# Splitting the one-hot embedding tables into high and low parts during start-up: the residual subtraction, its operands, and the scratch use of the Gram PSUM banks

A Trainium2 kernel in raw Bass, reviewed for correctness before it was run.

## The reference

~~~python
import numpy as np
import jax
import jax.numpy as jnp
def _softmax(x, axis=-1):
    return jax.nn.softmax(x, axis=axis)
def _gelu(x):
    return jax.nn.gelu(x, approximate=True)
def _silu(x):
    return jax.nn.silu(x)
def _sigmoid(x):
    return jax.nn.sigmoid(x)
def _layernorm(x, axis=-1, eps=1e-05):
    m = jnp.mean(x, axis=axis, keepdims=True)
    v = jnp.var(x, axis=axis, keepdims=True)
    return (x - m) / jnp.sqrt(v + eps)
def _scatter_add(tgt, idx, src, axis=0):
    return tgt.at[idx].add(src)
def _segment_sum(src, seg, n):
    return jax.ops.segment_sum(src, seg, n)
kernel_name = 'mk_dlrm_tower_d1_rec_r8_f699b3'
def setup_inputs(seed: int=0):
    np.random.seed(seed)
    _w = jnp.asarray
    def _rec_inputs():
        import jax
        import jax.numpy as jnp
        _tk = jax.random.key(seed)
        dense_ctx = jax.random.normal(jax.random.fold_in(_tk, 190), (2048, 16), jnp.float32)
        ids = jnp.stack([jax.random.randint(jax.random.fold_in(_tk, 200 + f), (2048,), 0, v, jnp.int32) for f, v in enumerate([125000, 12500, 12500, 1000, 12500, 1000, 12500, 1000, 1000, 12500, 1250, 1000, 12500, 1000, 1000, 1000, 1250, 12500, 1250, 12500, 12500, 1250, 1000, 1000, 1000, 1000, 1000])], axis=1)
        tbl_0 = 0.05 * jax.random.normal(jax.random.fold_in(_tk, 500 + 0), (125000, 128), jnp.float32)
        tbl_1 = 0.05 * jax.random.normal(jax.random.fold_in(_tk, 500 + 1), (12500, 128), jnp.float32)
        tbl_2 = 0.05 * jax.random.normal(jax.random.fold_in(_tk, 500 + 2), (12500, 128), jnp.float32)
        tbl_3 = 0.05 * jax.random.normal(jax.random.fold_in(_tk, 500 + 3), (1000, 128), jnp.float32)
        tbl_4 = 0.05 * jax.random.normal(jax.random.fold_in(_tk, 500 + 4), (12500, 128), jnp.float32)
        tbl_5 = 0.05 * jax.random.normal(jax.random.fold_in(_tk, 500 + 5), (1000, 128), jnp.float32)
        tbl_6 = 0.05 * jax.random.normal(jax.random.fold_in(_tk, 500 + 6), (12500, 128), jnp.float32)
        tbl_7 = 0.05 * jax.random.normal(jax.random.fold_in(_tk, 500 + 7), (1000, 128), jnp.float32)
        tbl_8 = 0.05 * jax.random.normal(jax.random.fold_in(_tk, 500 + 8), (1000, 128), jnp.float32)
        tbl_9 = 0.05 * jax.random.normal(jax.random.fold_in(_tk, 500 + 9), (12500, 128), jnp.float32)
        tbl_10 = 0.05 * jax.random.normal(jax.random.fold_in(_tk, 500 + 10), (1250, 128), jnp.float32)
        tbl_11 = 0.05 * jax.random.normal(jax.random.fold_in(_tk, 500 + 11), (1000, 128), jnp.float32)
        tbl_12 = 0.05 * jax.random.normal(jax.random.fold_in(_tk, 500 + 12), (12500, 128), jnp.float32)
        tbl_13 = 0.05 * jax.random.normal(jax.random.fold_in(_tk, 500 + 13), (1000, 128), jnp.float32)
        tbl_14 = 0.05 * jax.random.normal(jax.random.fold_in(_tk, 500 + 14), (1000, 128), jnp.float32)
        tbl_15 = 0.05 * jax.random.normal(jax.random.fold_in(_tk, 500 + 15), (1000, 128), jnp.float32)
        tbl_16 = 0.05 * jax.random.normal(jax.random.fold_in(_tk, 500 + 16), (1250, 128), jnp.float32)
        tbl_17 = 0.05 * jax.random.normal(jax.random.fold_in(_tk, 500 + 17), (12500, 128), jnp.float32)
        tbl_18 = 0.05 * jax.random.normal(jax.random.fold_in(_tk, 500 + 18), (1250, 128), jnp.float32)
        tbl_19 = 0.05 * jax.random.normal(jax.random.fold_in(_tk, 500 + 19), (12500, 128), jnp.float32)
        tbl_20 = 0.05 * jax.random.normal(jax.random.fold_in(_tk, 500 + 20), (12500, 128), jnp.float32)
        tbl_21 = 0.05 * jax.random.normal(jax.random.fold_in(_tk, 500 + 21), (1250, 128), jnp.float32)
        tbl_22 = 0.05 * jax.random.normal(jax.random.fold_in(_tk, 500 + 22), (1000, 128), jnp.float32)
        tbl_23 = 0.05 * jax.random.normal(jax.random.fold_in(_tk, 500 + 23), (1000, 128), jnp.float32)
        tbl_24 = 0.05 * jax.random.normal(jax.random.fold_in(_tk, 500 + 24), (1000, 128), jnp.float32)
        tbl_25 = 0.05 * jax.random.normal(jax.random.fold_in(_tk, 500 + 25), (1000, 128), jnp.float32)
        tbl_26 = 0.05 * jax.random.normal(jax.random.fold_in(_tk, 500 + 26), (1000, 128), jnp.float32)
        _rk = jax.random.fold_in(_tk, 7)
        W_top1 = 0.0521996 * jax.random.normal(jax.random.fold_in(_tk, 801), (367, 512), jnp.float32)
        W_top2 = 0.0441942 * jax.random.normal(jax.random.fold_in(_tk, 802), (512, 256), jnp.float32)
        W_top3 = 0.0625 * jax.random.normal(jax.random.fold_in(_tk, 803), (256, 1), jnp.float32)
        b_top1 = jnp.zeros((512,), jnp.float32)
        b_top2 = jnp.zeros((256,), jnp.float32)
        return (dense_ctx, ids, tbl_0, tbl_1, tbl_2, tbl_3, tbl_4, tbl_5, tbl_6, tbl_7, tbl_8, tbl_9, tbl_10, tbl_11, tbl_12, tbl_13, tbl_14, tbl_15, tbl_16, tbl_17, tbl_18, tbl_19, tbl_20, tbl_21, tbl_22, tbl_23, tbl_24, tbl_25, tbl_26, W_top1, b_top1, W_top2, b_top2, W_top3)
    dense_ctx, ids, tbl_0, tbl_1, tbl_2, tbl_3, tbl_4, tbl_5, tbl_6, tbl_7, tbl_8, tbl_9, tbl_10, tbl_11, tbl_12, tbl_13, tbl_14, tbl_15, tbl_16, tbl_17, tbl_18, tbl_19, tbl_20, tbl_21, tbl_22, tbl_23, tbl_24, tbl_25, tbl_26, W_top1, b_top1, W_top2, b_top2, W_top3 = _rec_inputs()
    def _L0_rec_setup():
        import jax, jax.numpy as jnp
        import numpy as np
        NUM_FEATURES = 27
        EMBED_DIM = 128
        BATCH = 4096
        key = jax.random.key(seed)
        inputs = jax.random.normal(key, (BATCH, NUM_FEATURES, EMBED_DIM), dtype=jnp.float32)
        return {'inputs': inputs}
    _L0_rec_all = _L0_rec_setup()
    _L0_rec_in = {k: v for k, v in _L0_rec_all.items() if k in ()}
    del _L0_rec_all
    return {'dense_ctx': dense_ctx, 'ids': ids, 'tbl_0': tbl_0, 'tbl_1': tbl_1, 'tbl_2': tbl_2, 'tbl_3': tbl_3, 'tbl_4': tbl_4, 'tbl_5': tbl_5, 'tbl_6': tbl_6, 'tbl_7': tbl_7, 'tbl_8': tbl_8, 'tbl_9': tbl_9, 'tbl_10': tbl_10, 'tbl_11': tbl_11, 'tbl_12': tbl_12, 'tbl_13': tbl_13, 'tbl_14': tbl_14, 'tbl_15': tbl_15, 'tbl_16': tbl_16, 'tbl_17': tbl_17, 'tbl_18': tbl_18, 'tbl_19': tbl_19, 'tbl_20': tbl_20, 'tbl_21': tbl_21, 'tbl_22': tbl_22, 'tbl_23': tbl_23, 'tbl_24': tbl_24, 'tbl_25': tbl_25, 'tbl_26': tbl_26, 'W_top1': W_top1, 'b_top1': b_top1, 'W_top2': W_top2, 'b_top2': b_top2, 'W_top3': W_top3}
def reference(dense_ctx, ids, tbl_0, tbl_1, tbl_2, tbl_3, tbl_4, tbl_5, tbl_6, tbl_7, tbl_8, tbl_9, tbl_10, tbl_11, tbl_12, tbl_13, tbl_14, tbl_15, tbl_16, tbl_17, tbl_18, tbl_19, tbl_20, tbl_21, tbl_22, tbl_23, tbl_24, tbl_25, tbl_26, W_top1, b_top1, W_top2, b_top2, W_top3):
    import jax
    import jax.numpy as jnp
    def _L0_rec_ref(inputs):
        import jax, jax.numpy as jnp
        import numpy as np
        NUM_FEATURES = 27
        EMBED_DIM = 128
        BATCH = 4096
        interactions = jnp.einsum('bnd,bmd->bnm', inputs, inputs)
        n = inputs.shape[1]
        i, j = jnp.triu_indices(n, k=1)
        return interactions[:, i, j]
    e = jnp.stack([tbl_0[ids[:, 0]], tbl_1[ids[:, 1]], tbl_2[ids[:, 2]], tbl_3[ids[:, 3]], tbl_4[ids[:, 4]], tbl_5[ids[:, 5]], tbl_6[ids[:, 6]], tbl_7[ids[:, 7]], tbl_8[ids[:, 8]], tbl_9[ids[:, 9]], tbl_10[ids[:, 10]], tbl_11[ids[:, 11]], tbl_12[ids[:, 12]], tbl_13[ids[:, 13]], tbl_14[ids[:, 14]], tbl_15[ids[:, 15]], tbl_16[ids[:, 16]], tbl_17[ids[:, 17]], tbl_18[ids[:, 18]], tbl_19[ids[:, 19]], tbl_20[ids[:, 20]], tbl_21[ids[:, 21]], tbl_22[ids[:, 22]], tbl_23[ids[:, 23]], tbl_24[ids[:, 24]], tbl_25[ids[:, 25]], tbl_26[ids[:, 26]]], axis=1)
    z = _L0_rec_ref(e)
    z = z.reshape(z.shape[0], -1)
    h = jnp.concatenate([z, dense_ctx], axis=1)
    h = jnp.maximum(h @ W_top1 + b_top1, 0.0)
    h = jnp.maximum(h @ W_top2 + b_top2, 0.0)
    y = h @ W_top3
    return y
_drawn_inputs = setup_inputs
def setup_inputs(seed=0):
    import zlib
    import numpy as np
    out = dict(_drawn_inputs(seed))
    spreads = {'b_top1': (0.0, 0.1), 'b_top2': (0.0, 0.1)}
    factors = {}
    for name, (base, spread) in spreads.items():
        noise = np.random.default_rng([zlib.crc32(name.encode()), seed]).standard_normal(out[name].shape)
        drawn = base * np.exp(spread * noise) if base else spread * noise
        out[name] = jnp.asarray(drawn.astype(out[name].dtype))
    for name, factor in factors.items():
        out[name] = (out[name] * factor).astype(out[name].dtype)
    return out
~~~

## The kernel before

This version passed the check below.

~~~python
from contextlib import ExitStack
import numpy as np
import concourse.bass as bass
from concourse import mybir
F32 = mybir.dt.float32
F32R = mybir.dt.float32r
I32 = mybir.dt.int32
ALU = mybir.AluOpType
ACT = mybir.ActivationFunctionType
P = 128
BATCH = 2048
NF = 27
DIM = 128
DENSE = 16
HID1, HID2 = 512, 256
M1, M2 = HID1 // P, HID2 // P
TILES = 2
PAIR = TILES * P
PAIRS = BATCH // PAIR
LAST = PAIRS - 1
VOCAB_ONEHOT = 1000
ROWS = 125
ROWS_PER = VOCAB_ONEHOT // ROWS
ONEHOT = [3, 5, 7, 8, 11, 13, 14, 15, 22, 23, 26]
GATHERED = [f for f in range(NF) if f not in ONEHOT]
NG, NO = len(GATHERED), len(ONEHOT)
SLOT_FEATURE = GATHERED + ONEHOT
ONEHOT_RING = 3
SETS = [list(range(NO // 2)), list(range(NO // 2, NO))]
HELD = max(len(features) for features in SETS)
LOOKUPS = [(0, 0, 2), (1, 0, 1), (1, 1, 2), (0, 2, 2), (1, 3, 2), (0, 4, 2), (1, 5, 2), (0, 6, 2), (1, 7, 1)]
IDS_SLOTS = 5
EMB_BANKS = 3
TURNS_A_BANK = 4
TURN_BANKS = -(-NG // TURNS_A_BANK)
def list_lookups():
    out, pieces = [], 0
    for group, p0, pairs in LOOKUPS:
        for k in SETS[group]:
            out.append((p0, k, p0, pairs, pieces))
            pieces += pairs
    return out
LOOKUP_LIST = list_lookups()
def cycle_lookups(p):
    return [i for i, lookup in enumerate(LOOKUP_LIST) if lookup[0] == p]
def turns_ahead(p, at):
    banks = [(t, n) for t in range(TILES if p == 0 else 1) for n in range(TURN_BANKS)]
    n = at - (len(cycle_lookups(p)) - len(banks))
    return banks[n:n + 1] if n >= 0 else []
def list_banks():
    out = []
    for p in range(PAIRS):
        for at, i in enumerate(cycle_lookups(p)):
            out += [("turn", p * TILES + t, n) for t, n in turns_ahead(p, at)]
            out.append(("look", i))
        if p > 0:
            out += [("turn", p * TILES + 1, n) for n in range(TURN_BANKS)]
    return out
BANK_LIST = list_banks()
BANK_INDEX = {bank: i for i, bank in enumerate(BANK_LIST)}
HALVES, ABREAST = 2, 2
QUARTERS = HALVES * ABREAST
GROUPS = P // QUARTERS
GRAM_COLS = ABREAST * NF
HALF_ROWS = P // HALVES
GRAM_PART = HALF_ROWS + GRAM_COLS
GROUPS_A_BANK = 8
GRAM_BANKS = 2
TILE_GRAMS = GROUPS // GROUPS_A_BANK
PAIR_GRAMS = TILES * TILE_GRAMS
RUN = TILES * GROUPS
SHIFTS = 14
FIRSTS = NF - 1
STEP_FIRSTS = (9, 9, 8)
STEPS = len(STEP_FIRSTS)
DENSE_PART = 0
DENSE_AT = 32
STORE_ROWS = 32
PAD = STORE_ROWS - NF
DRAM_ROWS = NF + 2 * PAD
MLP_CHUNKS = M1 + TILES
LAST_CHUNKS = M1 + 1
STAGES = 4
NQ = P
QUAD = 1
DENSE_COLUMN = (STEPS - 1) * P + DENSE_PART
def product_place(first, shift):
    step = min(first // STEP_FIRSTS[0], STEPS - 1)
    place = (shift - 1) * STEP_FIRSTS[step] + first - step * STEP_FIRSTS[0]
    if step == STEPS - 1:
        place += DENSE
    return step, place
def folded_pairs():
    seen, out = set(), []
    for first in range(FIRSTS):
        for shift in range(1, SHIFTS + 1):
            row, other = divmod(first * NF + first + shift, NF)
            pair = frozenset((row, other))
            if pair in seen:
                continue
            seen.add(pair)
            step, place = product_place(first, shift)
            slot = row if place >= row else row - NF
            out.append((step * P + place - slot, slot, other))
    assert len(out) == NF * (NF - 1) // 2
    return out
def build(nc, dense_t, ids_rows, ids_onehot, gathered_tables, onehot_tables, w1, w2, w3, b1, b2, out):
    with ExitStack() as ctx:
        def sb(name, shape, dt=F32):
            return ctx.enter_context(nc.sbuf_tensor(name, shape, dt))
        def sem(name):
            return ctx.enter_context(nc.semaphore(name))
        def bank(name):
            return ctx.enter_context(nc.psum_tensor(name, [P, 512], F32))
        idx = sb("idx", [P, PAIRS, TILES * NG], I32)
        ids_b = sb("ids_b", [P, IDS_SLOTS, TILES * PAIR], I32)
        rows = sb("rows", [P, TILES, NG, DIM])
        emb = sb("emb", [P, TILES, P, NF])
        gram = sb("gram", [P, ABREAST, NF, RUN])
        z = sb("z", [P, STEPS, PAIR])
        table_hi = sb("table_hi", [P, NO, ROWS_PER, DIM], F32R)
        table_lo = sb("table_lo", [P, NO, ROWS_PER, DIM], F32R)
        onehot = sb("onehot", [P, ONEHOT_RING, ROWS_PER * PAIR], F32R)
        ident = sb("ident", [P, P])
        w1_sb = sb("w1_sb", [P, STEPS, HID1])
        w2_sb = sb("w2_sb", [P, M1, HID2])
        columns = sb("columns", [P, M2 + M1 + M2])
        w3_sb = columns[:, 0:M2]
        b1_sb = columns[:, M2:M2 + M1]
        b2_sb = columns[:, M2 + M1:]
        rows23 = sb("rows23", [P, 2, HID2])
        b2_row, w3_row = rows23[:, 0, :], rows23[:, 1, :]
        dense = sb("dense", [P, 2, PAIR])
        held = sb("held", [P, HELD, PAIR])
        h1 = sb("h1", [P, M1, PAIR])
        y = sb("y", [P, 2, TILES])
        last_row = dense[0:1, 0, 0:P]
        row_id_i = z[:, STEPS - 1, 0:ROWS_PER].bitcast(I32)
        products = nc.dram_tensor("products", (2, DRAM_ROWS, NF, QUARTERS, RUN), F32)
        last_products = nc.dram_tensor("last_products", (TILES, DRAM_ROWS, NF, QUARTERS, GROUPS), F32)
        part = ROWS_PER * DIM
        gram_flat = gram[:, :, :, :].rearrange("p s j g -> p (s j g)")
        stages = [gram_flat[0:ROWS, k * part:(k + 1) * part] for k in range(STAGES - 1)]
        stages.append(h1[0:ROWS, :, :].rearrange("p m b -> p (m b)"))
        first_ids_i = rows23[0:NO, :, :].rearrange("k p b -> k (p b)").bitcast(I32)
        first_ids = table_lo[0:NO, NO - 1, 0:2 * PAIR // DIM, :].rearrange("k j d -> k (j d)")
        picks = sb("picks", [NO, NO], F32R)
        emb_ps = [bank(f"emb_ps{i}") for i in range(EMB_BANKS)]
        gram_ps = [bank(f"gram_ps{i}") for i in range(GRAM_BANKS)]
        mlp_ps = [bank(f"mlp_ps{i}") for i in range(2)]
        row_id = bank("row_id")
        spread_ps = mlp_ps
        rows_ps = spread_ps[(NO - 2) % len(spread_ps)]
        row_ps = emb_ps[0][0:1, 0:P]
        HALF_TABLE = part // GRAM_BANKS
        idx_loaded = [sem(f"idx_loaded{i}") for i in range(2)]
        ids_first = sem("ids_first")
        ids_first_f = sem("ids_first_f")
        picks_placed = sem("picks_placed")
        ids_spread = sem("ids_spread")
        ids_loaded = [sem(f"ids_loaded{i}") for i in range(IDS_SLOTS)]
        table_loaded = [sem(f"table_loaded{i}") for i in range(NO)]
        weights_loaded = sem("weights_loaded")
        dense_loaded = [sem(f"dense_loaded{i}") for i in range(2)]
        dense_placed = sem("dense_placed")
        held_taken = sem("held_taken")
        held_placed = sem("held_placed")
        gathered = [[sem(f"gathered{t}_{i}") for i in range(TURN_BANKS)] for t in range(TILES)]
        ident_steps = sem("ident_steps")
        table_rounded = sem("table_rounded")
        table_shown = sem("table_shown")
        table_split = sem("table_split")
        numbered = sem("numbered")
        onehot_ready = sem("onehot_ready")
        onehot_read = sem("onehot_read")
        turned = sem("turned")
        emb_taken = sem("emb_taken")
        gram_full = sem("gram_full")
        gram_taken = sem("gram_taken")
        products_out = sem("products_out")
        z_loaded = sem("z_loaded")
        last_z_loaded = [sem(f"last_z_loaded{t}") for t in range(TILES)]
        last_products_out = [sem(f"last_products_out{t}") for t in range(TILES)]
        mlp_full = sem("mlp_full")
        mlp_taken = sem("mlp_taken")
        columns_loaded = sem("columns_loaded")
        rows_spread = sem("rows_spread")
        rows_placed = sem("rows_placed")
        biased = sem("biased")
        scored = sem("scored")
        row_turned = sem("row_turned")
        row_taken = sem("row_taken")
        y_stored = [sem(f"y_stored{i}") for i in range(2)]
        Z_LOADS = STEPS
        TABLE_PARTS = ((0, 120), (120, ROWS))
        def step_places(step):
            first = DENSE if step == STEPS - 1 else 0
            return first, first + STEP_FIRSTS[step] * SHIFTS
        def stored_rows(q):
            half, s = divmod(q, ABREAST)
            row = half * HALF_ROWS + s * NF
            pad = PAD if q == QUARTERS - 1 else 0
            return row - pad, row - pad + STORE_ROWS, PAD - pad
        def turn_bank(n):
            return n * TURNS_A_BANK, min(TURNS_A_BANK, NG - n * TURNS_A_BANK)
        def turns_before(p, t, n=0):
            return (p * TILES + t) * TURN_BANKS + n
        def pieces_by(i):
            return LOOKUP_LIST[i][4] + LOOKUP_LIST[i][3]
        def tile_end(p, t):
            last = BANK_INDEX[("turn", p * TILES + t, TURN_BANKS - 1)]
            looks = [BANK_INDEX[("look", i)] for i, lookup in enumerate(LOOKUP_LIST) if lookup[0] == p]
            return max([last] + looks) + 1
        def store_position(engine, t, q):
            row, end, to = stored_rows(q)
            engine.dma_start(last_products[t, to:to + STORE_ROWS, :, q, :],
                             gram[row:end, q % ABREAST, :, t * GROUPS:(t + 1) * GROUPS]
                             ).then_inc(last_products_out[t], 16)
        block = ctx.enter_context(nc.Block())
        @block.sync
        def _(sp):
            def load_ids(i):
                _, k, p0, pairs, _ = LOOKUP_LIST[i]
                if i - NO >= IDS_SLOTS:
                    sp.wait_ge(onehot_ready, pieces_by(i - IDS_SLOTS))
                slot = (i - NO) % IDS_SLOTS
                width = pairs * PAIR
                sp.dma_start(ids_b[:, slot, 0:width], ids_onehot[k:k + 1, p0 * PAIR:p0 * PAIR + width]
                             .rearrange("k b -> (k b)").partition_broadcast(P)).then_inc(ids_loaded[slot], 16)
            def lookups_of(p):
                return [i for i, lookup in enumerate(LOOKUP_LIST) if lookup[0] == p]
            def load_dense(p):
                if p >= 2:
                    sp.wait_ge(dense_placed, p - 1)
                sp.dma_start(dense[DENSE_AT:DENSE_AT + DENSE, p % 2, :], dense_t[:, p * PAIR:(p + 1) * PAIR]
                             ).then_inc(dense_loaded[p % 2], 16)
            def load_table(n):
                if n >= STAGES:
                    sp.wait_ge(table_split, (n - STAGES + 1) * GRAM_BANKS)
                table = onehot_tables[n].rearrange("(p j) d -> p (j d)", j=ROWS_PER)
                for p0, p1 in TABLE_PARTS:
                    sp.dma_start(stages[n % STAGES][p0:p1, :], table[p0:p1, :]).then_inc(table_loaded[n], 16)
            def store_products(p):
                sp.wait_ge(gram_taken, (p + 1) * PAIR_GRAMS)
                for q in range(QUARTERS):
                    row, end, to = stored_rows(q)
                    sp.dma_start(products[p % 2, to:to + STORE_ROWS, :, q, :], gram[row:end, q % ABREAST, :, :]
                                 ).then_inc(products_out, 16)
            def entries(p, step):
                first = step * STEP_FIRSTS[0]
                offset = ((p % 2 * DRAM_ROWS + PAD) * NF + first * (NF + 1) + 1) * PAIR
                return bass.AP(products, offset, [[PAIR, SHIFTS], [(NF + 1) * PAIR, STEP_FIRSTS[step]], [1, PAIR]])
            def store_tile(t):
                sp.wait_ge(gram_taken, LAST * PAIR_GRAMS + (t + 1) * TILE_GRAMS)
                for q in range(QUARTERS if t == 0 else QUARTERS // 2):
                    store_position(sp, t, q)
            def tile_entries(t, step):
                first = step * STEP_FIRSTS[0]
                offset = ((t * DRAM_ROWS + PAD) * NF + first * (NF + 1) + 1) * P
                return bass.AP(last_products, offset, [[P, SHIFTS], [(NF + 1) * P, STEP_FIRSTS[step]], [1, P]])
            def load_tile_z(t):
                sp.wait_ge(mlp_full, (LAST - 1) * MLP_CHUNKS + M1)
                sp.wait_ge(last_products_out[t], QUARTERS * 16)
                c0 = t * P
                for step in range(STEPS):
                    first, end = step_places(step)
                    sp.dma_start(z[first:end, step, c0:c0 + P], tile_entries(t, step)).then_inc(last_z_loaded[t], 16)
            def load_z(p):
                if p > 0:
                    sp.wait_ge(mlp_full, (p - 1) * MLP_CHUNKS + M1)
                sp.wait_ge(products_out, (p + 1) * QUARTERS * 16)
                for step in range(STEPS):
                    first, end = step_places(step)
                    sp.dma_start(z[first:end, step, :], entries(p, step)).then_inc(z_loaded, 16)
            def store_y(p):
                sp.wait_ge(scored, (p + 1) * TILES)
                sp.dma_start(out[p * PAIR:(p + 1) * PAIR, :].rearrange("(s t) o -> s (t o)", t=TILES), y[:, p % 2, :]
                             ).then_inc(y_stored[p % 2], 16)
            def store_tile_y(t):
                first = LAST * PAIR + t * P
                if t == TILES - 1:
                    sp.wait_ge(row_taken, 1)
                    sp.dma_start(out[first:first + P, :].rearrange("n o -> o n"), last_row
                                 ).then_inc(y_stored[LAST % 2], 16)
                else:
                    sp.wait_ge(scored, LAST * TILES + t + 1)
                    sp.dma_start(out[first:first + P, :], y[:, LAST % 2, t:t + 1]).then_inc(y_stored[LAST % 2], 16)
            sp.dma_start(idx[:, 0, :], ids_rows[0, :, :]).then_inc(idx_loaded[0], 16)
            sp.dma_start(first_ids_i, ids_onehot[:, 0:2 * PAIR]).then_inc(ids_first, 16)
            for n in range(NO):
                load_table(n)
                if n == STAGES:
                    sp.dma_start(idx[:, 1:PAIRS, :], ids_rows[1:PAIRS, :, :].rearrange("a p f -> p a f")
                                 ).then_inc(idx_loaded[1], 16)
                if n == STAGES - 1:
                    for dst, src in ((w3_sb, w3), (b1_sb, b1), (b2_sb, b2)):
                        sp.dma_start(dst, src).then_inc(columns_loaded, 16)
            for dst, src in ((w1_sb[:], w1), (w2_sb[:], w2)):
                sp.dma_start(dst, src).then_inc(weights_loaded, 16)
            load_dense(0)
            load_dense(1)
            for i in lookups_of(1)[:IDS_SLOTS]:
                load_ids(i)
            for p in range(PAIRS):
                if p > 0:
                    for i in lookups_of(p)[IDS_SLOTS:]:
                        load_ids(i)
                    store_products(p - 1)
                    load_z(p - 1)
                    if p + 1 < PAIRS:
                        load_dense(p + 1)
                if 0 < p < LAST:
                    for i in lookups_of(p + 1)[:IDS_SLOTS]:
                        load_ids(i)
                if 0 < p < PAIRS - 1:
                    store_y(p - 1)
            store_tile(0)
            load_tile_z(0)
            store_tile(1)
            load_tile_z(1)
            store_y(LAST - 1)
            for t in range(TILES):
                store_tile_y(t)
            for par in range(2):
                sp.wait_ge(y_stored[par], 16 * (PAIRS // 2 + (TILES - 1 if par == LAST % 2 else 0)))
        @block.gpsimd
        def _(pool):
            nc.gpsimd.memset(ident[:], 0.0).then_inc(ident_steps, 1)
            nc.gpsimd.iota(row_id_i[:], pattern=[[1, ROWS_PER]], base=0,
                           channel_multiplier=ROWS_PER).then_inc(ident_steps, 1)
            pool.wait_ge(ident_steps, 2)
            nc.gpsimd.affine_select(out=ident[:], in_=ident[:], compare_op=ALU.not_equal, fill=1.0,
                                    base=0, pattern=[[-1, P]], channel_multiplier=1).then_inc(ident_steps, 1)
            def lookups_done(p, n):
                looks = cycle_lookups(p)
                pool.wait_ge(onehot_read, pieces_by(looks[n - 1]))
            def keep_back(p, t, f):
                n = f // TURNS_A_BANK
                if p > 0 and f % TURNS_A_BANK == 0:
                    pool.wait_ge(turned, turns_before(p - 1, t, n + 1))
                if p == 0:
                    if (t, f) == (0, 12):
                        lookups_done(0, 1)
                    elif (t, f) == (1, 0):
                        lookups_done(0, 2)
                    elif (t, f) == (1, 8):
                        lookups_done(0, 3)
                elif p == 1:
                    if (t, f) == (0, 8):
                        lookups_done(0, NO - 4)
                    elif (t, f) == (1, 0):
                        lookups_done(0, NO - 1)
                    elif (t, f) == (1, 8):
                        pool.wait_ge(gram_full, TILE_GRAMS)
                else:
                    chunk = (p - 2) * MLP_CHUNKS
                    grams = (p - 1) * PAIR_GRAMS
                    if (t, f) == (0, 0):
                        lookups_done(p - 1, 3)
                    elif (t, f) == (0, 2):
                        lookups_done(p - 1, 4)
                    elif (t, f) == (0, 8):
                        lookups_done(p - 1, len(cycle_lookups(p - 1)))
                    elif (t, f) == (0, 10):
                        pool.wait_ge(mlp_full, chunk + M1 // 2)
                    elif (t, f) == (0, 12):
                        pool.wait_ge(mlp_full, chunk + M1)
                    elif (t, f) == (1, 2):
                        pool.wait_ge(gram_full, grams + TILE_GRAMS)
                    elif (t, f) == (1, 4):
                        pool.wait_ge(mlp_full, chunk + M1 + TILES)
                    elif (t, f) == (1, 6):
                        pool.wait_ge(gram_full, grams + TILE_GRAMS + TILE_GRAMS // 2)
                    elif (t, f) == (1, 10):
                        pool.wait_ge(gram_full, grams + PAIR_GRAMS)
                    elif (t, f) == (1, 14):
                        lookups_done(p, 1)
            for p in range(PAIRS):
                if p < 2:
                    pool.wait_ge(idx_loaded[p], 16)
                for t in range(TILES):
                    for n in range(TURN_BANKS):
                        first, size = turn_bank(n)
                        for f in range(first, first + size):
                            if f % 2 == 0:
                                keep_back(p, t, f)
                            col = t * NG + f
                            pool.indirect_dma_start(
                                out=rows[:, t, f, :], out_offset=None, in_=gathered_tables[f],
                                in_offset=bass.IndirectOffsetOnAxis(ap=idx[:, p, col:col + 1], axis=0),
                            ).then_inc(gathered[t][n], 16)
        @block.tensor
        def _(pe):
            def free_emb_bank(bank):
                b = BANK_INDEX[bank]
                if b >= EMB_BANKS:
                    pe.wait_ge(emb_taken, b - EMB_BANKS + 1)
                return emb_ps[b % EMB_BANKS]
            def look_up(i):
                _, k, p0, pairs, piece = LOOKUP_LIST[i]
                ps = free_emb_bank(("look", i))
                if i < NO:
                    pe.wait_ge(table_split, (k + 1) * GRAM_BANKS)
                chunks = ROWS_PER // pairs
                width = pairs * PAIR
                for part in range(pairs):
                    pe.wait_ge(onehot_ready, piece + part + 1)
                    columns = onehot[0:ROWS, (piece + part) % ONEHOT_RING, :].rearrange("p (j b) -> p j b", b=width)
                    for c in range(chunks):
                        j = part * chunks + c
                        nc.tensor.matmul(ps[:, 0:width], table_hi[0:ROWS, k, j, :], columns[:, c, :],
                                         start=j == 0, stop=False)
                        last = nc.tensor.matmul(ps[:, 0:width], table_lo[0:ROWS, k, j, :], columns[:, c, :],
                                                start=False, stop=j == ROWS_PER - 1)
                    last.then_inc(onehot_read, 1)
            def turn(p, t, n):
                ps = free_emb_bank(("turn", p * TILES + t, n))
                first, size = turn_bank(n)
                pe.wait_ge(gathered[t][n], (p + 1) * 16 * size)
                for f in range(size):
                    last = nc.tensor.transpose(ps[:, f * P:(f + 1) * P], rows[:, t, first + f, :], ident[:])
                last.then_inc(turned, 1)
            def gram_products(p, t):
                pe.wait_ge(emb_taken, tile_end(p, t))
                for i in range(TILE_GRAMS):
                    a = p * PAIR_GRAMS + t * TILE_GRAMS + i
                    if a >= GRAM_BANKS:
                        pe.wait_ge(gram_taken, a - GRAM_BANKS + 1)
                    ps = gram_ps[a % GRAM_BANKS]
                    for b in range(GROUPS_A_BANK):
                        group = i * GROUPS_A_BANK + b
                        for half in range(HALVES):
                            first = group * QUARTERS + half * ABREAST
                            samples = emb[:, t, first:first + ABREAST, :].rearrange("d s f -> d (s f)")
                            last = nc.tensor.matmul(
                                ps[half * HALF_ROWS:half * HALF_ROWS + GRAM_COLS, b * GRAM_COLS:(b + 1) * GRAM_COLS],
                                samples, samples, start=True, stop=True)
                    last.then_inc(gram_full, 1)
            def layer1(p, t0, m, c0, c1):
                pe.wait_ge(dense_placed, p + 1)
                if m >= 2:
                    pe.wait_ge(mlp_taken, (p + t0) * M1 + m - 1)
                elif p + t0 > 0:
                    pe.wait_ge(scored, p * TILES + 1 if t0 else (p - 1) * TILES + m + 1)
                ps = mlp_ps[m % 2]
                for s in range(STEPS):
                    k = P if s == STEPS - 1 else STEP_FIRSTS[s] * SHIFTS
                    last = nc.tensor.matmul(ps[:, 0:c1 - c0], w1_sb[0:k, s, m * P:(m + 1) * P], z[0:k, s, c0:c1],
                                            start=s == 0, stop=s == STEPS - 1)
                last.then_inc(mlp_full, 1)
            def layer2(p, t0, t1):
                pe.wait_ge(mlp_taken, (p + t0) * M1 + M1)
                for t in range(t0, t1):
                    for k in range(M1):
                        last = nc.tensor.matmul(mlp_ps[t][:, 0:HID2], h1[:, k, t * P:(t + 1) * P], w2_sb[:, k, :],
                                                start=k == 0, stop=k == M1 - 1)
                    last.then_inc(mlp_full, 1)
            def spread_rows():
                pe.wait_ge(columns_loaded, 3 * 16)
                for n, column in enumerate((b2_sb, w3_sb)):
                    for m in range(M2):
                        c0 = n * HID2 + m * P
                        last = nc.tensor.matmul(rows_ps[:, c0:c0 + P], column[:, m:m + 1].broadcast_to([P, P]),
                                                ident[:], start=True, stop=True)
                last.then_inc(rows_spread, 1)
            def spread_ids(k):
                width = LOOKUP_LIST[k][3] * PAIR
                nc.tensor.matmul(spread_ps[k % len(spread_ps)][:, 0:width],
                                 picks[:, k:k + 1].broadcast_to([NO, P]), first_ids[:, 0:width],
                                 start=True, stop=True).then_inc(ids_spread, 1)
            pe.wait_ge(picks_placed, 1)
            pe.wait_ge(ids_first_f, 1)
            for k in range(len(spread_ps)):
                spread_ids(k)
            for p in range(PAIRS):
                for at, i in enumerate(cycle_lookups(p)):
                    for t, n in turns_ahead(p, at):
                        turn(p, t, n)
                    look_up(i)
                    if i + len(spread_ps) < NO:
                        spread_ids(i + len(spread_ps))
                    elif i == NO - 2:
                        spread_rows()
                if p > 0:
                    if p == 1:
                        pe.wait_ge(weights_loaded, 2 * 16)
                        pe.wait_ge(rows_placed, 1)
                    pe.wait_ge(z_loaded, p * Z_LOADS * 16)
                    for m in range(M1):
                        layer1(p - 1, 0, m, 0, PAIR)
                        turn(p, 1, m)
                        if p == LAST and m == M1 // 2 - 1:
                            gram_products(p, 0)
                if p < LAST:
                    gram_products(p, 0)
                if 0 < p < LAST:
                    layer2(p - 1, 0, TILES)
                gram_products(p, 1)
            layer2(LAST - 1, 0, TILES)
            for t in range(TILES):
                pe.wait_ge(last_z_loaded[t], Z_LOADS * 16)
                for m in range(M1):
                    layer1(LAST, t, m, t * P, (t + 1) * P)
                layer2(LAST, t, t + 1)
            pe.wait_ge(scored, PAIRS * TILES)
            nc.tensor.matmul(row_ps, y[:, LAST % 2, TILES - 1:TILES], ident[:], start=True, stop=True
                             ).then_inc(row_turned, 1)
        @block.vector
        def _(dve):
            def make_onehot(i, part):
                _, k, p0, pairs, piece = LOOKUP_LIST[i]
                width = pairs * PAIR
                chunks = ROWS_PER // pairs
                if i < NO:
                    dve.wait_ge(ids_spread, k + 1)
                    ids, row = spread_ps[k % len(spread_ps)][0:ROWS, 0:width], row_id_i
                else:
                    slot = (i - NO) % IDS_SLOTS
                    dve.wait_ge(ids_loaded[slot], ((i - NO) // IDS_SLOTS + 1) * 16)
                    ids, row = ids_b[0:ROWS, slot, 0:width], row_id
                seq = piece + part
                if seq >= ONEHOT_RING:
                    dve.wait_ge(onehot_read, seq - ONEHOT_RING + 1)
                operands = [ids.unsqueeze(1).broadcast_to([ROWS, chunks, width]),
                            row[0:ROWS, part * chunks:(part + 1) * chunks].unsqueeze(2).broadcast_to(
                                [ROWS, chunks, width])]
                if i < NO:
                    operands.reverse()
                nc.vector.tensor_tensor(
                    onehot[0:ROWS, seq % ONEHOT_RING, :].rearrange("p (j b) -> p j b", b=width),
                    *operands, ALU.is_equal).then_inc(onehot_ready, 1)
            dve.wait_ge(ids_first, 16)
            nc.vector.tensor_copy(first_ids, first_ids_i).then_inc(ids_first_f, 1)
            dve.wait_ge(ident_steps, 2)
            nc.vector.tensor_copy(row_id[:, 0:ROWS_PER], row_id_i[:]).then_inc(numbered, 1)
            dve.wait_ge(numbered, 1)
            for n in range(NO):
                parts = LOOKUP_LIST[n][3]
                first = parts if n == 0 else 1
                for part in range(first):
                    make_onehot(n, part)
                dve.wait_ge(table_loaded[n], 16 * len(TABLE_PARTS))
                for i in range(GRAM_BANKS):
                    dve.wait_ge(table_shown, n * GRAM_BANKS + i + 1)
                    c0 = i * HALF_TABLE
                    nc.vector.tensor_tensor(
                        table_lo[0:ROWS, n, :, :].rearrange("p j d -> p (j d)")[:, c0:c0 + HALF_TABLE],
                        stages[n % STAGES][:, c0:c0 + HALF_TABLE], gram_ps[i][0:ROWS, 0:HALF_TABLE],
                        ALU.subtract).then_inc(table_split, 1)
                for part in range(first, parts):
                    make_onehot(n, part)
            def score(p, t):
                n = p * TILES + t
                chunk = LAST * MLP_CHUNKS + t * LAST_CHUNKS if p == LAST else p * MLP_CHUNKS + t
                dve.wait_ge(mlp_full, chunk + M1 + 1)
                ps = mlp_ps[t][:, 0:HID2]
                nc.vector.tensor_tensor(ps, ps, b2_row, ALU.add).then_inc(biased, 1)
                dve.wait_ge(biased, n + 1)
                if p >= 2:
                    dve.wait_ge(y_stored[p % 2], p // 2 * 16)
                nc.vector.scalar_tensor_tensor(ps, ps, 0.0, w3_row, ALU.max, ALU.mult,
                                               accum_out=y[:, p % 2, t:t + 1]).then_inc(scored, 1)
            for p in range(1, PAIRS):
                pieces = [(i, part) for i, lookup in enumerate(LOOKUP_LIST) if lookup[0] == p
                          for part in range(lookup[3])]
                for i, part in pieces[:ONEHOT_RING]:
                    make_onehot(i, part)
                if p == 2:
                    dve.wait_ge(rows_placed, 1)
                if p >= 2:
                    for t in range(TILES):
                        score(p - 2, t)
                for i, part in pieces[ONEHOT_RING:]:
                    make_onehot(i, part)
            for p in (LAST - 1, LAST):
                for t in range(TILES):
                    score(p, t)
        @block.scalar
        def _(act):
            def round_table(n):
                act.wait_ge(table_loaded[n], 16 * len(TABLE_PARTS))
                rounded = table_hi[0:ROWS, n, :, :].rearrange("p j d -> p (j d)")
                nc.scalar.copy(rounded, stages[n % STAGES]).then_inc(table_rounded, 1)
            def show_table(n):
                rounded = table_hi[0:ROWS, n, :, :].rearrange("p j d -> p (j d)")
                act.wait_ge(table_rounded, n + 1)
                for i in range(GRAM_BANKS):
                    if n > 0:
                        act.wait_ge(table_split, (n - 1) * GRAM_BANKS + i + 1)
                    c0 = i * HALF_TABLE
                    nc.scalar.copy(gram_ps[i][0:ROWS, 0:HALF_TABLE], rounded[:, c0:c0 + HALF_TABLE].bitcast(F32)
                                   ).then_inc(table_shown, 1)
            def take_lookup(i):
                _, k, _, pairs, _ = LOOKUP_LIST[i]
                act.wait_ge(onehot_read, pieces_by(i))
                ps = emb_ps[BANK_INDEX[("look", i)] % EMB_BANKS]
                if pairs == 2:
                    nc.scalar.copy(held[:, k if k < len(SETS[0]) else k - len(SETS[0]), :], ps[:, PAIR:2 * PAIR]).then_inc(held_taken, 1)
                nc.scalar.copy(emb[:, :, :, NG + k], ps[:, 0:PAIR].rearrange("d (t b) -> d t b", t=TILES)
                               ).then_inc(emb_taken, 1)
            def place_held(p):
                for n, (group, p0, pairs) in enumerate(LOOKUPS):
                    if p0 == p - 1 and pairs == 2:
                        act.wait_ge(held_taken, sum((pairs - 1) * len(SETS[g]) for g, _, pairs in LOOKUPS[:n + 1]))
                        slot, size = NG + SETS[group][0], len(SETS[group])
                        nc.scalar.copy(emb[:, :, :, slot:slot + size].rearrange("d t b f -> d (t b) f"),
                                       held[:, 0:size, :].rearrange("d f b -> d b f")).then_inc(held_placed, 1)
                        act.wait_ge(held_placed, sum(pairs - 1 for _, _, pairs in LOOKUPS[:n + 1]))
            def take_turned(p, t, n):
                act.wait_ge(turned, turns_before(p, t, n + 1))
                first, size = turn_bank(n)
                ps = emb_ps[BANK_INDEX[("turn", p * TILES + t, n)] % EMB_BANKS]
                nc.scalar.copy(emb[:, t, :, first:first + size],
                               ps[:, 0:size * P].rearrange("d (f b) -> d b f", f=size)).then_inc(emb_taken, 1)
            def take_gram(p, t):
                if t == 0 and p > 0:
                    act.wait_ge(products_out, p * QUARTERS * 16)
                for i in range(TILE_GRAMS):
                    a = p * PAIR_GRAMS + t * TILE_GRAMS + i
                    act.wait_ge(gram_full, a + 1)
                    g0 = t * GROUPS + i * GROUPS_A_BANK
                    nc.scalar.copy(
                        gram[0:GRAM_PART, :, :, g0:g0 + GROUPS_A_BANK].rearrange("r s j g -> r (s j) g"),
                        gram_ps[a % GRAM_BANKS][0:GRAM_PART, 0:GROUPS_A_BANK * GRAM_COLS].rearrange(
                            "r (g c) -> r c g", c=GRAM_COLS)).then_inc(gram_taken, 1)
            def take_layer1(chunk, m, c0, c1):
                act.wait_ge(mlp_full, chunk + m + 1)
                columns_in = mlp_ps[m % 2][:, 0:c1 - c0]
                if c1 - c0 == PAIR:
                    samples = columns_in.rearrange("p (r t g) -> p t g r", r=QUARTERS // TILES, t=TILES)
                    placed = h1[:, m, :].rearrange("p (t g r) -> p t g r", t=TILES, r=QUARTERS // TILES)
                else:
                    samples = columns_in.rearrange("p (q g) -> p g q", q=QUARTERS)
                    placed = h1[:, m, c0:c1].rearrange("p (g q) -> p g q", q=QUARTERS)
                nc.scalar.activation(placed, samples, ACT.Relu, bias=b1_sb[:, m:m + 1]).then_inc(mlp_taken, 1)
            def place_dense(p):
                act.wait_ge(dense_loaded[p % 2], (p // 2 + 1) * 16)
                spans = [(0, PAIR)] if p < LAST else [(t * P, (t + 1) * P) for t in range(TILES)]
                for c0, c1 in spans:
                    last = nc.scalar.copy(
                        z[DENSE_PART:DENSE_PART + DENSE, STEPS - 1, c0:c1].rearrange("d (q g) -> d q g", q=QUARTERS),
                        dense[DENSE_AT:DENSE_AT + DENSE, p % 2, c0:c1].rearrange("d (g q) -> d q g", q=QUARTERS))
                last.then_inc(dense_placed, 1)
            act.wait_ge(ident_steps, 3)
            nc.scalar.copy(picks[:, :], ident[0:NO, 0:NO]).then_inc(picks_placed, 1)
            ahead = EMB_BANKS + 1
            for n in range(ahead):
                round_table(n)
                if n < 2:
                    show_table(n)
            for p in range(PAIRS):
                place_held(p)
                for at, i in enumerate(cycle_lookups(p)):
                    for t, n in turns_ahead(p, at):
                        take_turned(p, t, n)
                    take_lookup(i)
                    if i == NO - 2:
                        act.wait_ge(rows_spread, 1)
                        nc.scalar.copy(rows23[:, :, :].rearrange("p n h -> p (n h)"), rows_ps[:, :]
                                       ).then_inc(rows_placed, 1)
                    if i + 2 < NO:
                        show_table(i + 2)
                    if i + ahead < NO:
                        round_table(i + ahead)
                chunk = (p - 1) * MLP_CHUNKS
                if p > 0:
                    for m in range(M1):
                        take_layer1(chunk, m, 0, PAIR)
                        take_turned(p, 1, m)
                        if p == LAST and m == M1 // 2 - 1:
                            take_gram(p, 0)
                if p == 0:
                    act.wait_ge(table_split, NO * GRAM_BANKS)
                if p < LAST:
                    take_gram(p, 0)
                    place_dense(p)
                take_gram(p, 1)
            act.wait_ge(gram_taken, PAIRS * PAIR_GRAMS)
            for q in range(QUARTERS // 2, QUARTERS):
                store_position(act, TILES - 1, q)
            place_dense(LAST)
            for t in range(TILES):
                for m in range(M1):
                    take_layer1(LAST * MLP_CHUNKS + t * LAST_CHUNKS, m, t * P, (t + 1) * P)
            act.wait_ge(row_turned, 1)
            nc.scalar.copy(last_row, row_ps).then_inc(row_taken, 1)
def layer1_layout(w):
    laid = np.zeros((STEPS, P, HID1), w.dtype)
    for c, row, other in folded_pairs():
        i, j = sorted((SLOT_FEATURE[row], SLOT_FEATURE[other]))
        n = i * NF - i * (i + 1) // 2 + (j - i - 1)
        laid[c // NQ, (c % NQ) * QUAD + row] = w[n]
    q = DENSE_COLUMN % NQ
    laid[DENSE_COLUMN // NQ, q * QUAD:q * QUAD + DENSE] = w[NF * (NF - 1) // 2:]
    return laid.transpose(1, 0, 2)
def kernel(**inputs):
    import concourse.bacc as bacc
    from concourse.bass_utils import run_bass_kernel_spmd
    a = {k: np.asarray(v) for k, v in inputs.items()}
    ids = a["ids"]
    nc = bacc.Bacc("TRN2", target_bir_lowering=False, num_devices=1)
    arrays = {}
    def dram(name, array):
        arrays[name] = np.ascontiguousarray(array)
        return nc.dram_tensor(name, arrays[name].shape, mybir.dt.from_np(arrays[name].dtype),
                              kind="ExternalInput").ap()
    out = nc.dram_tensor("out", (BATCH, 1), F32, kind="ExternalOutput").ap()
    build(
        nc,
        dram("dense_t", a["dense_ctx"].T),
        dram("ids_rows", ids[:, GATHERED].reshape(PAIRS, TILES, P, NG).transpose(0, 2, 1, 3)
             .reshape(PAIRS, P, TILES * NG)),
        dram("ids_onehot", ids[:, ONEHOT].T),
        [dram(f"tbl_{f}_rows", a[f"tbl_{f}"]) for f in GATHERED],
        [dram(f"tbl_{f}_rows", a[f"tbl_{f}"]) for f in ONEHOT],
        dram("w1", layer1_layout(a["W_top1"])),
        dram("w2", a["W_top2"].reshape(M1, P, HID2).transpose(1, 0, 2)),
        dram("w3", a["W_top3"].reshape(M2, P).T),
        dram("b1", a["b_top1"].reshape(M1, P).T),
        dram("b2", a["b_top2"].reshape(M2, P).T),
        out,
    )
    r = run_bass_kernel_spmd(nc, [arrays], core_ids=[0])
    return r.results[0]["out"]
~~~

## The change

Each one-hot table is rounded to float32r in `table_hi`, and its residual goes to `table_lo`, so that two float32r matmuls recover nearly full precision. Previously ScalarE copied the rounded half-tables into the two Gram PSUM banks, and VectorE subtracted them from there in two instructions. The new version subtracts `table_hi`, viewed as float32, straight from SBUF in one instruction per table. This removes 22 ScalarE copies and the `table_shown` semaphore, and `table_split` now counts one per table.

~~~diff
--- before.py
+++ after.py
@@ -151,9 +151,8 @@
         row_id = bank("row_id")
         spread_ps = mlp_ps
         rows_ps = spread_ps[(NO - 2) % len(spread_ps)]
         row_ps = emb_ps[0][0:1, 0:P]
-        HALF_TABLE = part // GRAM_BANKS
         idx_loaded = [sem(f"idx_loaded{i}") for i in range(2)]
         ids_first = sem("ids_first")
         ids_first_f = sem("ids_first_f")
         picks_placed = sem("picks_placed")
@@ -167,9 +166,8 @@
         held_placed = sem("held_placed")
         gathered = [[sem(f"gathered{t}_{i}") for i in range(TURN_BANKS)] for t in range(TILES)]
         ident_steps = sem("ident_steps")
         table_rounded = sem("table_rounded")
-        table_shown = sem("table_shown")
         table_split = sem("table_split")
         numbered = sem("numbered")
         onehot_ready = sem("onehot_ready")
         onehot_read = sem("onehot_read")
@@ -235,9 +233,9 @@
                 sp.dma_start(dense[DENSE_AT:DENSE_AT + DENSE, p % 2, :], dense_t[:, p * PAIR:(p + 1) * PAIR]
                              ).then_inc(dense_loaded[p % 2], 16)
             def load_table(n):
                 if n >= STAGES:
-                    sp.wait_ge(table_split, (n - STAGES + 1) * GRAM_BANKS)
+                    sp.wait_ge(table_split, n - STAGES + 1)
                 table = onehot_tables[n].rearrange("(p j) d -> p (j d)", j=ROWS_PER)
                 for p0, p1 in TABLE_PARTS:
                     sp.dma_start(stages[n % STAGES][p0:p1, :], table[p0:p1, :]).then_inc(table_loaded[n], 16)
             def store_products(p):
@@ -399,9 +397,9 @@
             def look_up(i):
                 _, k, p0, pairs, piece = LOOKUP_LIST[i]
                 ps = free_emb_bank(("look", i))
                 if i < NO:
-                    pe.wait_ge(table_split, (k + 1) * GRAM_BANKS)
+                    pe.wait_ge(table_split, k + 1)
                 chunks = ROWS_PER // pairs
                 width = pairs * PAIR
                 for part in range(pairs):
                     pe.wait_ge(onehot_ready, piece + part + 1)
@@ -539,15 +537,13 @@
                 first = parts if n == 0 else 1
                 for part in range(first):
                     make_onehot(n, part)
                 dve.wait_ge(table_loaded[n], 16 * len(TABLE_PARTS))
-                for i in range(GRAM_BANKS):
-                    dve.wait_ge(table_shown, n * GRAM_BANKS + i + 1)
-                    c0 = i * HALF_TABLE
-                    nc.vector.tensor_tensor(
-                        table_lo[0:ROWS, n, :, :].rearrange("p j d -> p (j d)")[:, c0:c0 + HALF_TABLE],
-                        stages[n % STAGES][:, c0:c0 + HALF_TABLE], gram_ps[i][0:ROWS, 0:HALF_TABLE],
-                        ALU.subtract).then_inc(table_split, 1)
+                dve.wait_ge(table_rounded, n + 1)
+                nc.vector.tensor_tensor(
+                    table_lo[0:ROWS, n, :, :].rearrange("p j d -> p (j d)"), stages[n % STAGES],
+                    table_hi[0:ROWS, n, :, :].rearrange("p j d -> p (j d)").bitcast(F32),
+                    ALU.subtract).then_inc(table_split, 1)
                 for part in range(first, parts):
                     make_onehot(n, part)
             def score(p, t):
                 n = p * TILES + t
@@ -580,17 +576,8 @@
             def round_table(n):
                 act.wait_ge(table_loaded[n], 16 * len(TABLE_PARTS))
                 rounded = table_hi[0:ROWS, n, :, :].rearrange("p j d -> p (j d)")
                 nc.scalar.copy(rounded, stages[n % STAGES]).then_inc(table_rounded, 1)
-            def show_table(n):
-                rounded = table_hi[0:ROWS, n, :, :].rearrange("p j d -> p (j d)")
-                act.wait_ge(table_rounded, n + 1)
-                for i in range(GRAM_BANKS):
-                    if n > 0:
-                        act.wait_ge(table_split, (n - 1) * GRAM_BANKS + i + 1)
-                    c0 = i * HALF_TABLE
-                    nc.scalar.copy(gram_ps[i][0:ROWS, 0:HALF_TABLE], rounded[:, c0:c0 + HALF_TABLE].bitcast(F32)
-                                   ).then_inc(table_shown, 1)
             def take_lookup(i):
                 _, k, _, pairs, _ = LOOKUP_LIST[i]
                 act.wait_ge(onehot_read, pieces_by(i))
                 ps = emb_ps[BANK_INDEX[("look", i)] % EMB_BANKS]
@@ -645,10 +632,8 @@
             nc.scalar.copy(picks[:, :], ident[0:NO, 0:NO]).then_inc(picks_placed, 1)
             ahead = EMB_BANKS + 1
             for n in range(ahead):
                 round_table(n)
-                if n < 2:
-                    show_table(n)
             for p in range(PAIRS):
                 place_held(p)
                 for at, i in enumerate(cycle_lookups(p)):
                     for t, n in turns_ahead(p, at):
@@ -657,10 +642,8 @@
                     if i == NO - 2:
                         act.wait_ge(rows_spread, 1)
                         nc.scalar.copy(rows23[:, :, :].rearrange("p n h -> p (n h)"), rows_ps[:, :]
                                        ).then_inc(rows_placed, 1)
-                    if i + 2 < NO:
-                        show_table(i + 2)
                     if i + ahead < NO:
                         round_table(i + ahead)
                 chunk = (p - 1) * MLP_CHUNKS
                 if p > 0:
@@ -669,9 +652,9 @@
                         take_turned(p, 1, m)
                         if p == LAST and m == M1 // 2 - 1:
                             take_gram(p, 0)
                 if p == 0:
-                    act.wait_ge(table_split, NO * GRAM_BANKS)
+                    act.wait_ge(table_split, NO)
                 if p < LAST:
                     take_gram(p, 0)
                     place_dense(p)
                 take_gram(p, 1)
~~~

## The check

The check is the build for the chip, then a run in the instruction-level simulator with its race detector on. The run must end, and the outputs must be finite and agree with the reference within bounds. The ways it can end:

A. it passes
B. a data race: two accesses to the same memory (SBUF, PSUM or DRAM) that nothing orders, a PSUM bank conflict among them
C. a semaphore race: a wait that different increments can meet, or an increment or clear that is not ordered with a wait and can change what the wait sees
D. deadlock or hang: instructions wait on each other for ever, whether the build finds the cycle, the simulator stops, or the run times out
E. NaN or inf turns up in an output or on the way
F. wrong values: finite, but they differ from the reference by more than the check allows
G. a read of memory that was never written or still holds another tile's data, or an access out of bounds
H. the build refuses the kernel: no space, an operand or instruction that the hardware rules do not allow, or a check of the builder such as low-precision accumulation
I. the chip stops the program with an error

## The review, before the run

**Least trusted: the Gram banks, which lose a writer.** The removed `show_table` wrote `gram_ps[i][0:ROWS, 0:HALF_TABLE]`, that is partitions 0–124 and all 512 columns of both banks. It was meant as scratch, but it also initialised them.

After the change, only `gram_products` writes these banks. It writes `half * HALF_ROWS:half * HALF_ROWS + GRAM_COLS`. With `HALF_ROWS` = 64 and `GRAM_COLS` = 54, that is partitions 0–53 and 64–117.

The reader is `take_gram`: `gram_ps[a % GRAM_BANKS][0:GRAM_PART, 0:GROUPS_A_BANK * GRAM_COLS]`, with `GRAM_PART` = 118 and 432 columns. Partitions 54–63 lie inside that read, and nothing now writes them. `start=True` clears written-bits but stores no data in inactive partitions; the Trainium skill's PSUM page says those partitions keep their old data.

The first `take_gram(0, 0)` therefore reads ten never-written partitions, which the simulator holds as NaN. The earlier version read finite leftovers of a table there.

The bad rows do not reach the output. `stored_rows(1)` gives rows 27–58, so 54–58 go to DRAM rows 32–36. `entries` reaches at most flat entry 25·28+14 = 714, which is row 26, or DRAM row 31 after `PAD`. The final values would be finite and right. The failure is the ScalarE read itself, or the NaN it copies into `gram`. The kernel passes only if the simulator tolerates both.

**Counts of `table_split`.** There is one increment per table, 11 in all. The waits are `n - STAGES + 1` in `load_table`, `k + 1` in `look_up` and `NO` before `take_gram`. For the first eleven lookups `k` equals `i`, so all three match. No old multiple of `GRAM_BANKS` remains.

**`table_rounded`.** ScalarE increments it once per table in order, and VectorE waits for `n + 1`. The SBUF read of `table_hi` is ordered after its write. PE reads of `table_hi` follow transitively through `table_split`.

**Stage reuse.** Stage `n % 4` is refilled after `table_split` reaches `n - 3`. VectorE has then read it, and ScalarE has too, because the subtraction waited for rounding. The overlays on `gram` and `h1` stay protected by `act.wait_ge(table_split, NO)`.

**`first_ids` in `table_lo[:, 10]`.** `make_onehot(10, 0)` waits for `ids_spread` ≥ 11 before the subtraction overwrites it. Safe.

**`rows23` over `first_ids_i`.** ScalarE writes it after `rows_spread`, and PE had waited for `ids_first_f`. Safe without the removed ScalarE waits.

**`row_id_i` in `z`.** Its last use precedes the eleventh `table_split`, which ScalarE awaits before `place_dense(0)`. Safe.

**Deadlock.** ScalarE loses waits and gains none. `round_table(0..3)` needs only the first four loads. `round_table(i + 4)` follows `take_lookup(i)`, which needs split `i`, never split `i + 4`. No cycle.

**PSUM collisions.** The split no longer touches PSUM, and PE is now the first user of the Gram banks. `gram_full` and `gram_taken` order PE against ScalarE.

**Operand rules.** Both SBUF inputs start at partition 0, so the quadrant rule holds. All three operands are [125, 1024]. The float32r output and the float32 bitcast both existed before.

**Numerics.** The same rounded bits are subtracted; only their location changed.

**Leftover names.** No reference to `HALF_TABLE`, `show_table` or `table_shown` remains.

The open question is how the unwritten read is reported: as uninitialised memory, or as NaN on the way.

A 16%, B 2%, C 1%, D 1%, E 34%, F 1%, G 43%, H 1%, I 1%.

Forecast: G.

## The result

The version read memory that it had not written, or went out of bounds.

~~~text
RuntimeError: Attempt to read data for psum tensor gram_ps0 (id: 4) accessed memory that's partially uninitialized
~~~

## The repair

A later version passed the same check. Against the failing version:

~~~diff
--- before.py
+++ after.py
@@ -173,6 +173,7 @@
         onehot_read = sem("onehot_read")
         turned = sem("turned")
         emb_taken = sem("emb_taken")
+        banks_cleared = sem("banks_cleared")
         gram_full = sem("gram_full")
         gram_taken = sem("gram_taken")
         products_out = sem("products_out")
@@ -466,6 +467,7 @@
                 nc.tensor.matmul(spread_ps[k % len(spread_ps)][:, 0:width],
                                  picks[:, k:k + 1].broadcast_to([NO, P]), first_ids[:, 0:width],
                                  start=True, stop=True).then_inc(ids_spread, 1)
+            pe.wait_ge(banks_cleared, GRAM_BANKS)
             pe.wait_ge(picks_placed, 1)
             pe.wait_ge(ids_first_f, 1)
             for k in range(len(spread_ps)):
@@ -527,6 +529,8 @@
                 nc.vector.tensor_tensor(
                     onehot[0:ROWS, seq % ONEHOT_RING, :].rearrange("p (j b) -> p j b", b=width),
                     *operands, ALU.is_equal).then_inc(onehot_ready, 1)
+            for ps in gram_ps:
+                nc.vector.memset(ps[0:GRAM_PART, 0:GROUPS_A_BANK * GRAM_COLS], 0.0).then_inc(banks_cleared, 1)
             dve.wait_ge(ids_first, 16)
             nc.vector.tensor_copy(first_ids, first_ids_i).then_inc(ids_first_f, 1)
             dve.wait_ge(ident_steps, 2)
~~~

## Which parts matter

Each of these was run through the same check:

- only the part of the repair at lines 176 to 176 (from `gram_full = sem("gram_full")`) of the failing version: read memory that it had not written, or went out of bounds, as before
- the repair without its part at lines 469 to 469 (from `pe.wait_ge(picks_placed, 1)`) of the failing version: passed the check
- the repair without its part at lines 530 to 530 (from `dve.wait_ge(ids_first, 16)`) of the failing version: deadlocked ("DeadlockException: Deadlock detected! / simulate(): machine quiescent with 19 timeline(s) still parked — deadlock: /   core 0 I-1187: parked on SemWait { wait: SyncWait { sync_type: semaphore, id: 144, ant_name: Some("banks_cleared"), wait_mode: sem_ge_imm, wait_value: Some(2), wait_reg: None }, receive_overhead_ns: 12 }")

## Why

The fault shows in a read that the change did not touch, which lost a writer it depended on.

`gram_products` writes each Gram bank at `half * HALF_ROWS:half * HALF_ROWS + GRAM_COLS`. `HALF_ROWS` is 128 / 2 = 64 and `GRAM_COLS` is 2 · 27 = 54. The matmuls therefore fill partitions 0–53 and 64–117. The eight groups of a bank fill columns 0–431 of those partitions completely.

`take_gram` reads `gram_ps[a % GRAM_BANKS][0:GRAM_PART, 0:GROUPS_A_BANK * GRAM_COLS]`. `GRAM_PART` is 64 + 54 = 118, so it reads partitions 0–117. Partitions 54–63 lie in the read and in no matmul's output.

Before the change, `show_table` copied each half table to `gram_ps[i][0:ROWS, 0:HALF_TABLE]`. That is partitions 0–124 and all 512 columns of both banks. The gap thus held finite leftovers of a table. With the copies removed, `gram_products` is the banks' only writer.

The first reader is the first trip of `take_gram(0, 0)`. There `a` is 0, so the bank is `gram_ps0`. Most of the operand is written and ten partitions are not, which fits "accessed memory that's partially uninitialized" for `gram_ps0`.

The memset in the repair removes the fault: `nc.vector.memset(ps[0:GRAM_PART, 0:GROUPS_A_BANK * GRAM_COLS], 0.0)`. It covers exactly the region that `take_gram` reads, in both banks. The gap holds zeros from then on, since no matmul writes there. The matmuls overwrite the other rows, because each has `start=True`.

The runs of parts agree:

- The semaphore declaration alone fails as before. It does nothing by itself; the memset's `then_inc` and the TensorE wait name it.
- The repair without `pe.wait_ge(banks_cleared, GRAM_BANKS)` passes, so the check does not need that wait. VectorE issues the memsets before the copy that increments `ids_first_f`, and TensorE already waits for that semaphore before its first matmul.
- The repair without the memset deadlocks. TensorE waits at the head of its program for `banks_cleared` to reach 2, and nothing is left to increment it. That run shows the wait depends on the memset; it says nothing more about the Gram read.

The memset makes the read defined and changes no result. For q = 1, `stored_rows` gives gram rows 27–58, so gap rows 54–58 land in DRAM rows 32–36. `entries` ends at flat entry 25 · 28 + 14 = 714, which is row 26, or DRAM row 31 after `PAD`. `tile_entries` uses the same indices. No gap value reaches `z`.

The subtraction from SBUF and the new `table_split` counts stay as they were in the version that passed, so they are not at fault.

The message names the bank but neither the partitions nor the instruction; those come from the code. Two copies per bank that skip the gap would avoid this PSUM read (not run), but they would not be enough: the store for q = 1 reads `gram` rows 54–58, and there the stages write only flat columns 0–3071 of 3456, so the rest would have no writer.

## On a chip

By the code, the fault would not change the output on a chip: the stale rows are copied into `gram`, some are stored, and no load into `z` reads them. The Trainium skill's page on PSUM says data persists there between kernels and reads as 0.0 in a fresh process, so the read would return old contents or zeros. No chip run is shown, and only the checker is seen to object.

## The review in hindsight

The review was right in both letter and cause. The deciding step was to treat the deleted scratch copies as writes that some later reader might need: "It was meant as scratch, but it also initialised them."

It then set the written partitions, 0–53 and 64–117, against the read of 118 partitions and found rows 54–63 bare. It named `take_gram(0, 0)` as the first reader, and the tool named `gram_ps0`, the bank of that call's first trip.

It also followed the gap rows through `stored_rows` and `entries` and concluded that the output would be unharmed. That put wrong values at 1% and left open whether the simulator would tolerate the read (A at 16%) and, if not, whether the report would be G or E. No step in it was shown to be wrong.

## What to carry to other kernels

When a change deletes a write to a shared buffer, list every later read of that buffer and check that the remaining writers cover all of its partitions and columns. A scratch use can be the only thing that initialises a gap between two outputs. A rectangular read spanning two matmul outputs at partitions 0 and 64 also takes in the rows between them, and if nothing has written those rows the simulator refuses the read even when no result uses them. When a repair adds a wait, check whether an existing wait already gives the order: here the kernel passed the simulator check without it, which is not a chip run, and deadlocked when the wait was kept without its increments.
